# First full raw-Bass version of the layernorm, gated recurrence and top-2 expert kernel, with five hand-synchronised engine streams and float32r hi/lo matmuls

A Trainium2 kernel in raw Bass, reviewed for correctness before it was run.

## The reference

~~~python
import numpy as np
import jax
import jax.numpy as jnp
def _softmax(x, axis=-1):
    return jax.nn.softmax(x, axis=axis)
def _gelu(x):
    return jax.nn.gelu(x, approximate=True)
def _silu(x):
    return jax.nn.silu(x)
def _sigmoid(x):
    return jax.nn.sigmoid(x)
def _layernorm(x, axis=-1, eps=1e-05):
    m = jnp.mean(x, axis=axis, keepdims=True)
    v = jnp.var(x, axis=axis, keepdims=True)
    return (x - m) / jnp.sqrt(v + eps)
def _scatter_add(tgt, idx, src, axis=0):
    return tgt.at[idx].add(src)
def _segment_sum(src, seg, n):
    return jax.ops.segment_sum(src, seg, n)
kernel_name = 'mk_recurrent_d1_jaxref_r2_0768df'
def setup_inputs(seed: int=0):
    np.random.seed(seed)
    _w = jnp.asarray
    def _L0_attn_setup():
        import jax, jax.numpy as jnp
        import numpy as np
        B, T, D, R = (8, 1024, 1024, 4)
        key = jax.random.key(seed)
        ks = jax.random.split(key, 9)
        u = jax.random.normal(ks[0], (B, T, D), dtype=jnp.float32)
        a = 3.0 + 0.2 * jax.random.uniform(ks[1], (D,), dtype=jnp.float32)
        b = 0.02 * jax.random.normal(ks[2], (D,), dtype=jnp.float32)
        c = 0.02 * jax.random.normal(ks[3], (D,), dtype=jnp.float32)
        d = 0.02 * jax.random.normal(ks[4], (D,), dtype=jnp.float32)
        gate_w = jax.random.normal(ks[5], (D, D), dtype=jnp.float32) / np.float32(np.sqrt(D))
        gate_b = jnp.zeros((D,), dtype=jnp.float32)
        d_lr_u = 0.02 * jax.random.normal(ks[6], (D, R), dtype=jnp.float32)
        d_lr_v = 0.02 * jax.random.normal(ks[7], (R, D), dtype=jnp.float32)
        return {'u': u, 'a': a, 'b': b, 'c': c, 'd': d, 'gate_w': gate_w, 'gate_b': gate_b, 'd_lr_u': d_lr_u, 'd_lr_v': d_lr_v}
    _L0_attn_in = _L0_attn_setup()
    def _L0_ffn_setup():
        import jax, jax.numpy as jnp
        import numpy as np
        TOP_K = 2
        key = jax.random.key(seed)
        ks = jax.random.split(key, 5)
        B, S, D, INTER, E = (4, 1024, 1024, 1024, 8)
        x = jax.random.normal(ks[0], (B, S, D), dtype=jnp.float32)
        w1 = jax.random.normal(ks[1], (INTER, D), dtype=jnp.float32) * (1.0 / np.sqrt(D))
        w3 = jax.random.normal(ks[2], (INTER, INTER), dtype=jnp.float32) * (1.0 / np.sqrt(INTER))
        w2 = jax.random.normal(ks[3], (D, INTER), dtype=jnp.float32) * (1.0 / np.sqrt(INTER))
        wr = jax.random.normal(ks[4], (E, D), dtype=jnp.float32) * (1.0 / np.sqrt(D))
        return {'x': x, 'w1': w1, 'w3': w3, 'w2': w2, 'wr': wr}
    _L0_ffn_in = _L0_ffn_setup()
    _d = {'L0_attn_u': _L0_attn_in['u'], 'L0_attn_a': _L0_attn_in['a'], 'L0_attn_b': _L0_attn_in['b'], 'L0_attn_c': _L0_attn_in['c'], 'L0_attn_d': _L0_attn_in['d'], 'L0_attn_gate_w': _L0_attn_in['gate_w'], 'L0_attn_gate_b': _L0_attn_in['gate_b'], 'L0_attn_d_lr_u': _L0_attn_in['d_lr_u'], 'L0_attn_d_lr_v': _L0_attn_in['d_lr_v'], 'L0_ffn_w1': _L0_ffn_in['w1'], 'L0_ffn_w3': _L0_ffn_in['w3'], 'L0_ffn_w2': _L0_ffn_in['w2'], 'L0_ffn_wr': _L0_ffn_in['wr']}
    _x0 = _d['L0_attn_u']
    _d['L0_attn_u'] = jax.random.normal(jax.random.fold_in(jax.random.key(seed), 1), (4, 1024, 1024), dtype=_x0.dtype)
    del _x0
    return _d
def reference(L0_attn_u, L0_attn_a, L0_attn_b, L0_attn_c, L0_attn_d, L0_attn_gate_w, L0_attn_gate_b, L0_attn_d_lr_u, L0_attn_d_lr_v, L0_ffn_w1, L0_ffn_w3, L0_ffn_w2, L0_ffn_wr):
    def _L0_attn_ref(u, a, b, c, d, gate_w, gate_b, d_lr_u, d_lr_v):
        import jax, jax.numpy as jnp
        import numpy as np
        B, T, D, R = (8, 1024, 1024, 4)
        Bs, Ts, Ds = u.shape
        rank = d_lr_u.shape[1]
        g = jax.nn.sigmoid(jnp.einsum('btd,ed->bte', u, gate_w) + gate_b)
        u_g = u * g
        aa = jnp.tanh(a)
        u_mean = jnp.mean(u_g, axis=1, keepdims=True)
        d_lr = u_mean @ d_lr_u @ d_lr_v / max(1.0, float(rank))
        d_eff = d + d_lr
        G = jnp.cumprod(jnp.broadcast_to(aa, (Ts, Ds)), axis=0)
        bu = b * u_g
        G_safe = G.at[0].set(jnp.maximum(G[0], 1e-06))
        z = bu / G_safe
        s = G * jnp.cumsum(z, axis=1)
        y = c * s + d_eff * u_g
        return y
    def _L0_ffn_ref(x, w1, w3, w2, wr):
        import jax, jax.numpy as jnp
        import numpy as np
        TOP_K = 2
        B, S, D = x.shape
        xr = x.reshape(-1, D)
        route_probs = jax.nn.softmax(xr @ wr.T, axis=-1)
        routes_k, indices_k = jax.lax.top_k(route_probs, TOP_K)
        gates = routes_k / jnp.sum(routes_k, axis=-1, keepdims=True)
        h = jax.nn.silu(xr @ w1.T)
        h = jax.nn.silu(h @ w3.T)
        h = h @ w2.T
        out = jnp.zeros_like(xr)
        for k in range(TOP_K):
            out = out.at[indices_k[:, k]].add(gates[:, k:k + 1] * h)
        return out.reshape(B, S, D)
    x = L0_attn_u
    xn = _layernorm(x, axis=-1)
    s = _L0_attn_ref(xn, L0_attn_a, L0_attn_b, L0_attn_c, L0_attn_d, L0_attn_gate_w, L0_attn_gate_b, L0_attn_d_lr_u, L0_attn_d_lr_v)
    g = _silu(_L0_ffn_ref(xn, L0_ffn_w1, L0_ffn_w3, L0_ffn_w2, L0_ffn_wr))
    x = x + s * g
    return x
_drawn_inputs = setup_inputs
def setup_inputs(seed=0):
    import zlib
    import numpy as np
    out = dict(_drawn_inputs(seed))
    spreads = {'L0_attn_gate_b': (0.0, 0.8)}
    factors = {'L0_attn_a': 8.0,
     'L0_attn_b': 8.0,
     'L0_attn_c': 8.0,
     'L0_attn_gate_w': 4.385,
     'L0_attn_d_lr_u': 8.0,
     'L0_attn_d_lr_v': 8.0,
     'L0_ffn_w1': 7.842,
     'L0_ffn_w3': 2.955,
     'L0_ffn_wr': 8.0}
    for name, (base, spread) in spreads.items():
        noise = np.random.default_rng([zlib.crc32(name.encode()), seed]).standard_normal(out[name].shape)
        drawn = base * np.exp(spread * noise) if base else spread * noise
        out[name] = jnp.asarray(drawn.astype(out[name].dtype))
    for name, factor in factors.items():
        out[name] = (out[name] * factor).astype(out[name].dtype)
    return out
~~~

## The kernel

A first version; none has passed the check yet.

The reference scatters every token's FFN result into rows 0 to 7, so only eight output rows differ from x. The kernel copies all other rows, runs the gate over the first sequence for its mean, and reduces the second FFN layer with a token-by-expert matrix before applying w2. The gate, w1, w3 and w2 matmuls split each operand into float32r high and low parts and sum three products to keep near-fp32 accuracy. One `plan()` list gives all engines the same step order, and semaphores with counted waits order a three-slot load ring, eight PSUM banks and reused SBUF tiles.

~~~python
from contextlib import ExitStack
import concourse.bass as bass
from concourse import mybir
P = 128
D = 1024
KT = D // P
TOK = 4096
SEQ = 1024
CH = 512
NCH = TOK // CH
TPC = CH // P
E = 8
RANK = 4
EPS = 1e-5
SLOTS = 3
F32 = mybir.dt.float32
F32R = mybir.dt.float32r
U32 = mybir.dt.uint32
ALU = mybir.AluOpType
ACT = mybir.ActivationFunctionType
AX = mybir.AxisListType
CA, CB, CC, CD, CG, CU, CV, CW, CN = 0, 8, 16, 24, 32, 40, 72, 104, 168
class Waiter:
    def __init__(self, eng):
        self.eng = eng
        self.seen = {}
    def __call__(self, sem, value):
        if value > self.seen.get(id(sem), 0):
            self.seen[id(sem)] = value
            self.eng.wait_ge(sem, value)
def plan():
    visits = []
    for t in range(TPC):
        visits.append((t, "X", False))
    for t in range(TPC, 2 * TPC):
        visits.append((t, "H", False))
    for t in range(TPC, TOK // P):
        visits.append((t, "X", True))
    weights = [(m, k) for m in ("g", "w1", "w3", "w2") for k in range(KT)]
    groups, steps = [], []
    second = []
    def mm(*g):
        groups.append(g)
        steps.append(("MM", len(groups) - 1))
        if g[0] == "L2":
            second.append(len(groups) - 1)
    def s(*a):
        steps.append(a)
    s("XA", 0)
    for v in range(TPC):
        if v + 1 < TPC:
            s("XA", v + 1)
        s("XB", v)
        s("XT", v)
    for k in range(KT):
        s("W", k)
    for e in range(KT):
        if e == 0:
            s("XA", TPC)
        if e % 2 == 0:
            s("XB", TPC + e // 2)
            if e < 6:
                s("XA", TPC + e // 2 + 1)
        mm("G", 0, e)
        if e % 2 == 0:
            s("XT", TPC + e // 2)
        else:
            s("W", KT + e // 2)
    for e in range(KT):
        mm("G", 1, e)
        if e % 2 == 0:
            s("W", KT + 4 + e // 2)
    for c in range(NCH):
        nxt = 2 * TPC + c * TPC
        for f in range(KT):
            if f == KT - 1 and c + 1 < NCH:
                s("XA", nxt)
            mm("L1", c, f)
            if c == 0:
                s("W", 2 * KT + f)
                if f < 4:
                    s(f"AT{f}", 0)
            if f == 0 and c > 0:
                s("PH", 8 * c - 1)
            if f == 4:
                s("LG", c)
            if f == 5:
                s("RA", c)
            if f == 6:
                s("RB", c)
        for j in range(TPC):
            if c + 1 < NCH:
                s("XB", nxt + j)
                if j + 1 < TPC:
                    s("XA", nxt + j + 1)
            for h in range(2):
                mm("L2", c, j, h)
                if j + h > 0:
                    s("PH", 8 * c + 2 * j + h - 1)
                if h == 0 and c + 1 < NCH:
                    s("XT", nxt + j)
                if c + 1 == NCH:
                    s("W", 3 * KT + 2 * j + h)
                    if j == 2:
                        s("Y8", h)
    s("PH", 8 * NCH - 1)
    s("FIN", 0)
    return visits, weights, groups, second, steps
def program(nc, x, gwT, w1T, w3T, w2T, small, out):
    visits, weights, groups, second, steps = plan()
    gat = {g: n for n, g in enumerate(groups)}
    items = [(s[0], s[1]) for s in steps if s[0] in ("XA", "W")]
    ring_of = {it: n for n, it in enumerate(items)}
    w_dram = {"g": gwT, "w1": w1T, "w3": w3T, "w2": w2T}
    t_need = [2 * TPC] + [2 * TPC * (c + 2) for c in range(1, NCH)]
    with ExitStack() as ctx:
        def sb(name, shape, dt=F32):
            return ctx.enter_context(nc.sbuf_tensor(name, shape, dt))
        def sem(name):
            return ctx.enter_context(nc.semaphore(name))
        W1h, W1l = sb("W1h", [P, KT, D], F32R), sb("W1l", [P, KT, D], F32R)
        W3h, W3l = sb("W3h", [P, KT, D], F32R), sb("W3l", [P, KT, D], F32R)
        Xh, Xl = sb("Xh", [P, KT, CH], F32R), sb("Xl", [P, KT, CH], F32R)
        Hh, Hl = sb("Hh", [P, KT, CH], F32R), sb("Hl", [P, KT, CH], F32R)
        ring = sb("ring", [P, SLOTS, D])
        xn = sb("xn", [P, D])
        tmp = sb("tmp", [P, 2, CH])
        h2h, h2l = sb("h2h", [P, CH], F32R), sb("h2l", [P, CH], F32R)
        lg16 = sb("lg16", [16, CH])
        cst = sb("cst", [P, CN])
        ident = sb("ident", [P, P])
        ones = sb("ones", [P, P])
        two = sb("two", [16, E])
        iota = sb("iota", [P, E])
        wrr = sb("wrr", [P, KT, 2 * E], F32R)
        st = sb("st", [P, 2, 12])
        mv = sb("mv", [P, 2, 2])
        ve = sb("ve", [P, 2])
        rs = sb("rs", [P, 2])
        mhalf = sb("mhalf", [P, 1])
        L = sb("L", [P, TPC, E])
        m8 = sb("m8", [P, TPC, E])
        ix = sb("ix", [P, TPC, E], U32)
        ixf = sb("ixf", [P, TPC, 2])
        dl = sb("dl", [P, TPC])
        th = sb("th", [P, TPC])
        g12 = sb("g12", [P, 2, TPC])
        Pa = sb("Pa", [P, TPC, E])
        Pb = sb("Pb", [P, TPC, E])
        Pr = sb("Pr", [P, TPC, 2 * E], F32R)
        hb = sb("hb", [P, KT])
        aa = sb("aa", [P, KT])
        us = sb("us", [P, 2, KT])
        um = sb("um", [P, KT])
        pr = sb("pr", [P, KT, RANK])
        prs = sb("prs", [P, RANK])
        rr = sb("rr", [P, RANK])
        de = sb("de", [P, KT])
        ug8 = sb("ug8", [P, KT, E])
        Gt = sb("Gt", [P, KT, E])
        Gi = sb("Gi", [P, KT, E])
        y = sb("y", [P, KT, E])
        oh, ol = (h[:, 0:KT * E].rearrange("p (k e) -> p k e", e=E) for h in (h2h, h2l))
        main = [ctx.enter_context(nc.psum_tensor(f"main{i}", [P, CH], F32)) for i in range(3)]
        tb = [ctx.enter_context(nc.psum_tensor(f"tb{i}", [P, CH], F32)) for i in range(2)]
        lgp = ctx.enter_context(nc.psum_tensor("lgp", [P, CH], F32))
        acc = [ctx.enter_context(nc.psum_tensor(f"acc{i}", [P, CH], F32)) for i in range(2)]
        s_ld = [sem(f"s_ld{i}") for i in range(SLOTS)]
        s_st = [sem(f"s_st{i}") for i in range(SLOTS)]
        s_cp = sem("s_cp")
        s_cst = sem("s_cst")
        s_id = sem("s_id")
        s_po = sem("s_po")
        s_hb = sem("s_hb")
        s_wrh = sem("s_wrh")
        s_wr = sem("s_wr")
        s_dv = sem("s_dv")
        s_mv = sem("s_mv")
        s_rs = sem("s_rs")
        s_xn = sem("s_xn")
        s_T = sem("s_T")
        s_thi = sem("s_thi")
        s_tlo = sem("s_tlo")
        s_whi = sem("s_whi")
        s_wlo = sem("s_wlo")
        s_mm = sem("s_mm")
        s_ev = sem("s_ev")
        s_lo = sem("s_lo")
        s_ph = sem("s_ph")
        s_lg = sem("s_lg")
        s_lge = sem("s_lge")
        s_lgt = sem("s_lgt")
        s_lgc = sem("s_lgc")
        s_dl = sem("s_dl")
        s_th = sem("s_th")
        s_p = sem("s_p")
        s_um = sem("s_um")
        s_ra = sem("s_ra")
        s_att = sem("s_att")
        s_y = sem("s_y")
        s_yt = sem("s_yt")
        s_ye = sem("s_ye")
        s_x8 = sem("s_x8")
        s_f = sem("s_f")
        s_fa = sem("s_fa")
        s_fv = sem("s_fv")
        s_out = sem("s_out")
        NI, NV, NW = len(items), len(visits), len(weights)
        slot_of = [n % SLOTS for n in range(NI)]
        x8_slot, a16_slot, fin_slot = [(NI + i) % SLOTS for i in range(3)]
        a16 = ring[0:16, a16_slot, :]
        x8 = ring[0:E, x8_slot, :]
        fin = ring[0:E, fin_slot, :]
        y8 = xn[0:E, :]
        def loaded(wait, it):
            n = ring_of[it]
            wait(s_ld[n % SLOTS], 16 * (n // SLOTS + 1))
        def dest(v):
            t, where, _ = visits[v]
            hi, lo = (Xh, Xl) if where == "X" else (Hh, Hl)
            return hi, lo, (t % TPC) * P
        def w_dst(w):
            m, k = weights[w]
            hi, lo = (W1h, W1l) if m in ("w1", "w2") else (W3h, W3l)
            return hi[:, k, :], lo[:, k, :]
        def gate_x(c):
            return (Xh, Xl) if c == 0 else (Hh, Hl)
        block = ctx.enter_context(nc.Block())
        @block.sync
        def _(eng):
            wait = Waiter(eng)
            stored = [0] * SLOTS
            def store(n):
                kind, i = items[n]
                if kind != "XA" or not visits[i][2]:
                    return
                t = visits[i][0]
                loaded(wait, items[n])
                eng.dma_start(out[t * P:(t + 1) * P, :], ring[:, slot_of[n], :]).then_inc(s_st[slot_of[n]], 16)
                stored[slot_of[n]] += 16
            def free(n):
                if n < SLOTS:
                    return
                kind, i = items[n - SLOTS] if n - SLOTS < NI else (None, 0)
                if kind == "XA":
                    wait(s_xn, i + 1)
                    if stored[n % SLOTS]:
                        wait(s_st[n % SLOTS], stored[n % SLOTS])
                elif kind == "W":
                    wait(s_wlo, i + 1)
            for n in range(NI):
                free(n)
                kind, i = items[n]
                if kind == "XA":
                    t = visits[i][0]
                    src = x[t * P:(t + 1) * P, :]
                else:
                    m, k = weights[i]
                    src = w_dram[m][k * P:(k + 1) * P, :]
                eng.dma_start(ring[:, slot_of[n], :], src).then_inc(s_ld[slot_of[n]], 16)
                if n >= 1:
                    store(n - 1)
                if (kind, i) == ("W", 2 * KT - 1):
                    eng.dma_start(out[E:CH, :], x[E:CH, :]).then_inc(s_cp, 16)
            store(NI - 1)
            free(NI)
            eng.dma_start(x8, x[0:E, :]).then_inc(s_x8, 16)
            for h in range(2):
                wait(s_f, 3 + h)
                eng.dma_start(out[0:E, h * CH:(h + 1) * CH], fin[:, h * CH:(h + 1) * CH]).then_inc(s_out, 16)
            wait(s_cp, 16)
            for q in range(SLOTS):
                wait(s_st[q], stored[q])
            wait(s_out, 32)
        @block.gpsimd
        def _(eng):
            wait = Waiter(eng)
            eng.memset(ident[:, :], 0.0).then_inc(s_po, 1)
            eng.memset(ones[:, :], 1.0).then_inc(s_id, 1)
            eng.memset(two[:, :], 0.0).then_inc(s_po, 1)
            eng.memset(mhalf[:, :], -0.5).then_inc(s_po, 1)
            wait(s_po, 2)
            eng.affine_select(out=ident[:, :], in_=ident[:, :], compare_op=ALU.not_equal, fill=1.0,
                              base=0, pattern=[[-1, P]], channel_multiplier=1).then_inc(s_id, 1)
            eng.affine_select(out=two[:, :], in_=two[:, :], compare_op=ALU.not_equal, fill=1.0,
                              base=0, pattern=[[-1, E]], channel_multiplier=1).then_inc(s_po, 1)
            wait(s_po, 4)
            eng.affine_select(out=two[:, :], in_=two[:, :], compare_op=ALU.not_equal, fill=1.0,
                              base=-E, pattern=[[-1, E]], channel_multiplier=1).then_inc(s_id, 1)
            eng.iota(iota[:, :], pattern=[[1, E]], base=0, channel_multiplier=0,
                     allow_small_or_imprecise_dtypes=True).then_inc(s_id, 1)
            n = 4
            for v in range(NV):
                b = v % 2
                wait(s_mv, v + 1)
                eng.tensor_scalar(ve[:, b:b + 1], mv[:, b, 1:2], EPS, None, ALU.add).then_inc(s_po, 1)
                n += 1
                wait(s_po, n)
                eng.tensor_tensor(rs[:, b:b + 1], ve[:, b:b + 1], mhalf[:, :], ALU.pow).then_inc(s_rs, 1)
        @block.scalar
        def _(eng):
            wait = Waiter(eng)
            eng.dma_start(cst[:, :], small).then_inc(s_cst, 16)
            wait(s_cst, 16)
            eng.activation(hb[:, :], cst[:, CG:CG + KT], ACT.Copy, scale=0.5).then_inc(s_hb, 1)
            eng.activation(aa[:, :], cst[:, CA:CA + KT], ACT.Tanh).then_inc(s_hb, 1)
            eng.activation(wrr[:, :, 0:E], cst[:, CW:CW + KT * E].rearrange("p (k e) -> p k e", e=E),
                           ACT.Copy).then_inc(s_wrh, 1)
            for kind, i in steps:
                if kind == "W":
                    m, k = weights[i]
                    loaded(wait, (kind, i))
                    if m == "w3":
                        wait(s_mm, gat[("G", 1, KT - 1)] + 1)
                    if m == "w2":
                        wait(s_mm, gat[("L1", NCH - 1, KT - 1)] + 1)
                    eng.activation(w_dst(i)[0], ring[:, slot_of[ring_of[(kind, i)]], :], ACT.Copy).then_inc(s_whi, 1)
                elif kind == "XT":
                    hi, lo, t0 = dest(i)
                    for h in range(2):
                        wait(s_T, 2 * i + h + 1)
                        eng.activation(hi[:, 4 * h:4 * h + 4, t0:t0 + P],
                                       tb[h][:, :].rearrange("p (k t) -> p k t", t=P), ACT.Copy).then_inc(s_thi, 1)
                elif kind == "MM":
                    g = groups[i]
                    wait(s_mm, i + 1)
                    if i >= 2:
                        wait(s_lo, i - 1)
                    ps = main[i % 3][:, :]
                    if g[0] == "G":
                        e = g[2]
                        wait(s_hb, 1)
                        eng.activation(tmp[:, i % 2, :], ps, ACT.Tanh, bias=hb[:, e:e + 1], scale=0.5).then_inc(s_ev, 1)
                        continue
                    eng.activation(tmp[:, i % 2, :], ps, ACT.Silu)
                    if g[0] == "L1":
                        hi = Hh[:, g[2], :]
                    else:
                        hi = h2h[:, :]
                        wait(s_ph, second.index(i))
                    eng.activation(hi, ps, ACT.Silu).then_inc(s_ev, 1)
                elif kind == "LG":
                    wait(s_lg, i + 1)
                    eng.activation(lg16[:, :], lgp[0:16, :], ACT.Copy).then_inc(s_lge, 1)
                elif kind == "RB":
                    wait(s_dl, i + 1)
                    eng.activation(th[:, :], dl[:, :], ACT.Tanh, scale=0.5).then_inc(s_th, 1)
                elif kind == "Y8":
                    wait(s_yt, i + 1)
                    eng.activation(y8[:, i * CH:(i + 1) * CH], lgp[0:E, :], ACT.Copy).then_inc(s_ye, 1)
                elif kind == "FIN":
                    wait(s_ph, 8 * NCH)
                    wait(s_wlo, NW)
                    eng.activation(a16[:, 0:CH], acc[0][0:16, :], ACT.Copy).then_inc(s_fa, 1)
                    wait(s_f, 1)
                    eng.activation(oh, lgp[:, 0:KT * E].rearrange("p (k e) -> p k e", e=E),
                                   ACT.Copy).then_inc(s_fa, 1)
                    for h in range(2):
                        wait(s_mm, len(groups) + h + 1)
                        eng.activation(tmp[0:E, h, :], main[h][0:E, :], ACT.Silu).then_inc(s_fa, 1)
        @block.tensor
        def _(eng):
            wait = Waiter(eng)
            wait(s_id, 4)
            def three(ps, sh, sl, mh, ml, first, last):
                eng.matmul(ps, sh, mh, start=first, stop=False)
                eng.matmul(ps, sh, ml, start=False, stop=False)
                return eng.matmul(ps, sl, mh, start=False, stop=last)
            for kind, i in steps:
                if kind == "XT":
                    wait(s_xn, i + 1)
                    for h in range(2):
                        if i >= 1:
                            wait(s_tlo, 2 * i + h - 1)
                        for q in range(4):
                            k = 4 * h + q
                            mm = eng.transpose(tb[h][:, q * P:(q + 1) * P], xn[:, k * P:(k + 1) * P], ident[:, :])
                        mm.then_inc(s_T, 1)
                elif kind == "MM":
                    g = groups[i]
                    ps = main[i % 3][:, :]
                    if i >= 3:
                        wait(s_ev, i - 2)
                    if g[0] == "G":
                        wait(s_tlo, 2 * TPC * (g[1] + 1))
                    elif g[0] == "L1":
                        wait(s_tlo, t_need[g[1]])
                    for k in range(KT):
                        first, last = k == 0, k == KT - 1
                        if g[0] == "G":
                            mh, ml = gate_x(g[1])
                            e = g[2]
                            wait(s_wlo, k + 1)
                            mm = three(ps, W3h[:, k, e * P:(e + 1) * P], W3l[:, k, e * P:(e + 1) * P],
                                       mh[:, k, :], ml[:, k, :], first, last)
                        elif g[0] == "L1":
                            f = g[2]
                            wait(s_wlo, KT + k + 1)
                            mm = three(ps, W1h[:, k, f * P:(f + 1) * P], W1l[:, k, f * P:(f + 1) * P],
                                       Xh[:, k, :], Xl[:, k, :], first, last)
                        else:
                            c, j, h = g[1:]
                            wait(s_wlo, 2 * KT + k + 1)
                            wait(s_lo, gat[("L1", c, k)] + 1)
                            mm = three(ps, Hh[:, k, j * P:(j + 1) * P], Hl[:, k, j * P:(j + 1) * P],
                                       W3h[:, k, h * CH:(h + 1) * CH], W3l[:, k, h * CH:(h + 1) * CH], first, last)
                    mm.then_inc(s_mm, 1)
                elif kind == "PH":
                    c, j, h = groups[second[i]][1:]
                    wait(s_p, c + 1)
                    wait(s_lo, second[i] + 1)
                    eng.matmul(acc[h][0:16, :], Pr[:, j, :], h2h[:, :], start=(i < 2), stop=False)
                    eng.matmul(acc[h][0:16, :], Pr[:, j, :], h2l[:, :], start=False,
                               stop=(i >= 8 * NCH - 2)).then_inc(s_ph, 1)
                elif kind == "AT1":
                    wait(s_um, 1)
                    eng.matmul(lgp[:, 0:RANK], ones[:, :], prs[:, :], start=True, stop=True).then_inc(s_ra, 1)
                elif kind == "LG":
                    wait(s_wr, 1)
                    wait(s_att, 1)
                    if i >= 1:
                        wait(s_lgc, i)
                    for k in range(KT):
                        eng.matmul(lgp[0:16, :], wrr[:, k, :], Xh[:, k, :], start=(k == 0), stop=False)
                        mm = eng.matmul(lgp[0:16, :], wrr[:, k, :], Xl[:, k, :], start=False, stop=(k == KT - 1))
                    mm.then_inc(s_lg, 1)
                elif kind == "RA":
                    wait(s_lge, i + 1)
                    for j in range(TPC):
                        mm = eng.matmul(lgp[:, j * E:(j + 1) * E], lg16[:, j * P:(j + 1) * P], two[:, :],
                                        start=True, stop=True)
                    mm.then_inc(s_lgt, 1)
                elif kind == "Y8":
                    wait(s_y, 1)
                    wait(s_lgc, NCH)
                    if i:
                        wait(s_ye, i)
                    for q in range(4):
                        mm = eng.matmul(lgp[0:E, q * P:(q + 1) * P], y[:, 4 * i + q, :], ident[:, :],
                                        start=True, stop=True)
                    mm.then_inc(s_yt, 1)
                elif kind == "FIN":
                    wait(s_fa, 1)
                    wait(s_fv, 1)
                    wait(s_ye, 2)
                    for k in range(KT):
                        mm = eng.matmul(lgp[:, k * E:(k + 1) * E], a16[:, k * P:(k + 1) * P], two[:, :],
                                        start=True, stop=True)
                    mm.then_inc(s_f, 1)
                    wait(s_ev, len(groups))
                    wait(s_fa, 2)
                    wait(s_wlo, NW)
                    for h in range(2):
                        ps = main[h][0:E, :]
                        cols = slice(h * CH, (h + 1) * CH)
                        for k in range(KT):
                            eng.matmul(ps, oh[:, k, :], W1h[:, k, cols], start=(k == 0), stop=False)
                            eng.matmul(ps, oh[:, k, :], W1l[:, k, cols], start=False, stop=False)
                        wait(s_fv, 2)
                        for k in range(KT):
                            mm = eng.matmul(ps, ol[:, k, :], W1h[:, k, cols], start=False, stop=(k == KT - 1))
                        mm.then_inc(s_mm, 1)
        @block.vector
        def _(eng):
            wait = Waiter(eng)
            count = [0]
            def link(ins):
                count[0] += 1
                ins.then_inc(s_dv, 1)
                wait(s_dv, count[0])
            def tt(o, a, b, op):
                return eng.tensor_tensor(o, a, b, op)
            wait(s_wrh, 1)
            tt(wrr[:, :, E:2 * E], cst[:, CW:CW + KT * E].rearrange("p (k e) -> p k e", e=E),
               wrr[:, :, 0:E].bitcast(F32), ALU.subtract).then_inc(s_wr, 1)
            def attention():
                wait(s_ra, 1)
                link(eng.tensor_copy(rr[:, :], lgp[:, 0:RANK]))
                dv = cst[:, CV:CV + KT * RANK].rearrange("p (k r) -> p k r", r=RANK)
                link(tt(pr[:, :, :], dv, rr[:, :].unsqueeze(1).to_broadcast([P, KT, RANK]), ALU.mult))
                link(eng.tensor_reduce(de[:, :], pr[:, :, :], AX.X, ALU.add))
                link(eng.scalar_tensor_tensor(de[:, :], de[:, :], 1.0 / max(1.0, float(RANK)), cst[:, CD:CD + KT],
                                              ALU.mult, ALU.add))
                wait(s_hb, 2)
                link(eng.tensor_copy(Gt[:, :, 0], aa[:, :]))
                for t in range(1, E):
                    link(tt(Gt[:, :, t], Gt[:, :, t - 1], aa[:, :], ALU.mult))
                link(eng.tensor_copy(Gi[:, :, :], Gt[:, :, :]))
                link(eng.tensor_scalar(Gi[:, :, 0], Gt[:, :, 0], 1e-6, None, ALU.max))
                link(eng.reciprocal(Gi[:, :, :], Gi[:, :, :]))
                def col(c0):
                    return cst[:, c0:c0 + KT].unsqueeze(2).to_broadcast([P, KT, E])
                link(tt(y[:, :, :], ug8[:, :, :], col(CB), ALU.mult))
                link(tt(y[:, :, :], y[:, :, :], Gi[:, :, :], ALU.mult))
                for t in range(1, E):
                    link(tt(y[:, :, t], y[:, :, t], y[:, :, t - 1], ALU.add))
                link(tt(y[:, :, :], y[:, :, :], Gt[:, :, :], ALU.mult))
                link(tt(y[:, :, :], y[:, :, :], col(CC), ALU.mult))
                link(tt(ug8[:, :, :], ug8[:, :, :], de[:, :].unsqueeze(2).to_broadcast([P, KT, E]), ALU.mult))
                tt(y[:, :, :], y[:, :, :], ug8[:, :, :], ALU.add).then_inc(s_y, 1)
            for kind, i in steps:
                if kind == "XA":
                    b = i % 2
                    src = ring[:, slot_of[ring_of[(kind, i)]], :]
                    loaded(wait, (kind, i))
                    eng.bn_stats(st[:, b, 0:6], src[:, 0:CH])
                    link(eng.bn_stats(st[:, b, 6:12], src[:, CH:D]))
                    eng.bn_aggr(mv[:, b, :], st[:, b, :]).then_inc(s_mv, 1)
                elif kind == "XB":
                    b = i % 2
                    wait(s_rs, i + 1)
                    if i:
                        wait(s_T, 2 * i)
                    eng.tensor_scalar(xn[:, :], ring[:, slot_of[ring_of[("XA", i)]], :], mv[:, b, 0:1], rs[:, b:b + 1],
                                      ALU.subtract, ALU.mult).then_inc(s_xn, 1)
                elif kind == "XT":
                    hi, lo, t0 = dest(i)
                    for h in range(2):
                        wait(s_thi, 2 * i + h + 1)
                        tt(lo[:, 4 * h:4 * h + 4, t0:t0 + P], tb[h][:, :].rearrange("p (k t) -> p k t", t=P),
                           hi[:, 4 * h:4 * h + 4, t0:t0 + P].bitcast(F32), ALU.subtract).then_inc(s_tlo, 1)
                elif kind == "W":
                    wait(s_whi, i + 1)
                    hi, lo = w_dst(i)
                    tt(lo, ring[:, slot_of[ring_of[(kind, i)]], :], hi.bitcast(F32), ALU.subtract).then_inc(s_wlo, 1)
                elif kind == "MM":
                    g = groups[i]
                    if g[0] == "G":
                        c, e = g[1:]
                        hi, lo = gate_x(c)
                        wait(s_tlo, 2 * TPC * (c + 1))
                        link(tt(lgp[:, :], hi[:, e, :].bitcast(F32), lo[:, e, :].bitcast(F32), ALU.add))
                        wait(s_ev, i + 1)
                        ins = eng.scalar_tensor_tensor(lgp[:, :], tmp[:, i % 2, :], 1.0, lgp[:, :], ALU.add, ALU.mult,
                                                       accum_out=us[:, c, e:e + 1])
                        ins.then_inc(s_lo, 1)
                        wait(s_lo, i + 1)
                        if c == 0:
                            link(eng.tensor_scalar(ug8[:, e, :], lgp[:, 0:E], 0.5, None, ALU.mult))
                        continue
                    wait(s_ev, i + 1)
                    hi, lo = (Hh[:, g[2], :], Hl[:, g[2], :]) if g[0] == "L1" else (h2h[:, :], h2l[:, :])
                    tt(lo, tmp[:, i % 2, :], hi.bitcast(F32), ALU.subtract).then_inc(s_lo, 1)
                elif kind == "AT0":
                    link(tt(um[:, :], us[:, 0, :], us[:, 1, :], ALU.add))
                    link(eng.tensor_scalar(um[:, :], um[:, :], 0.5 / SEQ, None, ALU.mult))
                    du = cst[:, CU:CU + KT * RANK].rearrange("p (k r) -> p k r", r=RANK)
                    link(tt(pr[:, :, :], du, um[:, :].unsqueeze(2).to_broadcast([P, KT, RANK]), ALU.mult))
                    eng.tensor_reduce(prs[:, :], pr[:, :, :].rearrange("p k r -> p r k"), AX.X, ALU.add).then_inc(s_um, 1)
                elif kind == "AT2":
                    attention()
                    tt(um[:, :], um[:, :], um[:, :], ALU.mult).then_inc(s_att, 1)
                elif kind == "RA":
                    wait(s_lgt, i + 1)
                    eng.tensor_copy(L[:, :, :], lgp[:, 0:TPC * E].rearrange("p (j e) -> p j e", e=E)).then_inc(s_lgc, 1)
                    wait(s_lgc, i + 1)
                    for j in range(TPC):
                        ins = eng.max(m8[:, j, :], L[:, j, :])
                    link(ins)
                    for j in range(TPC):
                        eng.max_index(ix[:, j, :], m8[:, j, :], L[:, j, :])
                    tt(dl[:, :], m8[:, :, 0], m8[:, :, 1], ALU.subtract).then_inc(s_dl, 1)
                    wait(s_dl, i + 1)
                    link(eng.tensor_copy(ixf[:, :, :], ix[:, :, 0:2]))
                elif kind == "RB":
                    wait(s_th, i + 1)
                    eng.tensor_scalar(g12[:, 0, :], th[:, :], 0.5, 0.5, ALU.mult, ALU.add)
                    link(eng.tensor_scalar(g12[:, 1, :], th[:, :], -0.5, 0.5, ALU.mult, ALU.add))
                    for j in range(TPC):
                        for r, o in ((0, Pa), (1, Pb)):
                            ins = eng.tensor_scalar(o[:, j, :], iota[:, :], ixf[:, j, r:r + 1], g12[:, r, j:j + 1],
                                                    ALU.is_equal, ALU.mult)
                    link(ins)
                    link(tt(Pa[:, :, :], Pa[:, :, :], Pb[:, :, :], ALU.add))
                    link(eng.tensor_copy(Pr[:, :, 0:E], Pa[:, :, :]))
                    tt(Pr[:, :, E:2 * E], Pa[:, :, :], Pr[:, :, 0:E].bitcast(F32), ALU.subtract).then_inc(s_p, 1)
                elif kind == "FIN":
                    wait(s_ph, 8 * NCH)
                    eng.tensor_copy(a16[:, CH:D], acc[1][0:16, :]).then_inc(s_fv, 1)
                    wait(s_fa, 2)
                    tt(ol, lgp[:, 0:KT * E].rearrange("p (k e) -> p k e", e=E), oh.bitcast(F32),
                       ALU.subtract).then_inc(s_fv, 1)
                    wait(s_x8, 16)
                    for h in range(2):
                        cols = slice(h * CH, (h + 1) * CH)
                        wait(s_fa, 3 + h)
                        link(tt(fin[:, cols], tmp[0:E, h, :], y8[:, cols], ALU.mult))
                        tt(fin[:, cols], fin[:, cols], x8[:, cols], ALU.add).then_inc(s_f, 1)
def kernel(**inputs):
    import numpy as np
    import concourse.bacc as bacc
    from concourse.bass_utils import run_bass_kernel_spmd
    nc = bacc.Bacc("TRN2", target_bir_lowering=False, num_devices=1, dynamic_dma_scratch_size=1024)
    t = {k: np.asarray(v) for k, v in inputs.items()}
    def rows(v):
        return np.ascontiguousarray(v.reshape(KT, P, -1).transpose(1, 0, 2).reshape(P, -1))
    small = np.concatenate(
        [rows(t["L0_attn_" + n]) for n in ("a", "b", "c", "d", "gate_b", "d_lr_u")]
        + [rows(t["L0_attn_d_lr_v"].T), rows(t["L0_ffn_wr"].T)], axis=1)
    arrays = {
        "x": np.ascontiguousarray(t["L0_attn_u"].reshape(TOK, D)),
        "gwT": np.ascontiguousarray(t["L0_attn_gate_w"].T),
        "w1T": np.ascontiguousarray(t["L0_ffn_w1"].T),
        "w3T": np.ascontiguousarray(t["L0_ffn_w3"].T),
        "w2T": np.ascontiguousarray(t["L0_ffn_w2"].T),
        "small": np.ascontiguousarray(small),
    }
    args = [nc.dram_tensor(n, a.shape, mybir.dt.from_np(a.dtype), kind="ExternalInput").ap() for n, a in arrays.items()]
    out = nc.dram_tensor("out", (TOK, D), F32, kind="ExternalOutput").ap()
    program(nc, *args, out)
    r = run_bass_kernel_spmd(nc, [arrays], core_ids=[0])
    return r.results[0]["out"].reshape(t["L0_attn_u"].shape)
~~~

## The check

The check is the build for the chip, then a run in the instruction-level simulator with its race detector on. The run must end, and the outputs must be finite and agree with the reference within bounds. The ways it can end:

A. it passes
B. a data race: two accesses to the same memory (SBUF, PSUM or DRAM) that nothing orders, a PSUM bank conflict among them
C. a semaphore race: a wait that different increments can meet, or an increment or clear that is not ordered with a wait and can change what the wait sees
D. deadlock or hang: instructions wait on each other for ever, whether the build finds the cycle, the simulator stops, or the run times out
E. NaN or inf turns up in an output or on the way
F. wrong values: finite, but they differ from the reference by more than the check allows
G. a read of memory that was never written or still holds another tile's data, or an access out of bounds
H. the build refuses the kernel: no space, an operand or instruction that the hardware rules do not allow, or a check of the builder such as low-precision accumulation
I. the chip stops the program with an error

## The review, before the run

**Final handshake on `s_f` (least trusted).** Every increment of `s_f` in the program:
- The tensor engine's FIN does `mm.then_inc(s_f, 1)` once, after the eight `lgp` matmuls. The count is 1, and the scalar engine's `wait(s_f, 1)` consumes it.
- The vector engine's FIN loop ends each half with `tt(fin[:, cols], fin[:, cols], x8[:, cols], ALU.add).then_inc(s_f, 1)`. The count goes to 2, then 3.
- The `link(...)` in that loop increments `s_dv`. The two closing matmul groups increment `s_mm`. Neither touches `s_f`.

The total is 3. The sync engine does `wait(s_f, 3 + h)` for h = 0 and 1, so it waits for 3 and then 4. The first wait passes, one half late. The second can never pass, so columns 512 to 1023 of rows 0 to 7 are never stored and the sync stream never ends. The `3 + h` form is right for `s_fa`, which ACT raises twice before its loop (a16, `oh`). `s_f` has only one increment before its loop, so it needs `2 + h`.

**Load ring.** There are 36 visits and 32 weight rows, so NI = 68. `free(n)` waits on `s_xn` plus the pending store, or on `s_wlo`, for item n-3. In step order each of those consumers precedes the load that needs it, for example XB4 before XA6. The final slots are x8 = 2, a16 = 0, fin = 1. The a16 writes follow W30 through `s_lo` and `s_ph`, or through `s_wlo`. Safe.

**`main`, `tmp`, `h2h`, `Hh`.** The tensor engine waits `s_ev` ≥ i-2 before reusing `main[i % 3]`. ACT waits `s_lo` ≥ i-1 before reusing `tmp[:, i % 2]`. `wait(s_ph, second.index(i))` guards `h2h`. L1(0,f) overwrites `Hh[:, f]` at group 16+f, when `s_lo` ≥ 15+f; the vector engine's gate read of it was group 8+f. Safe.

**Transposes.** XB waits `s_T` ≥ 2i before rewriting `xn`. The tensor engine waits `s_tlo` ≥ 2i+h-1 before rewriting `tb[h]`. `t_need[1]` = 24 equals two increments for each of 12 visits. ACT overwrites `Xh` only after transposes that follow L1 and LG in tensor-engine order. Safe.

**`lgp` bank.** The chain is gate scratch, `s_um`, `s_ra`, `s_att`, then LG/`s_lg`/`s_lge`/`s_lgt`/`s_lgc`, with Y8 and FIN behind `s_lgc` = 8 and `s_ye` = 2. No two engines touch it unordered. PSUM uses 3+2+1+2 = 8 banks, exactly full. The `acc` banks each open once, for i < 2.

**Same-engine dependencies.** Vector read-after-write pairs go through `link` or a wait on their own semaphore, except `mv`, which is ordered through Pool by the wait on `s_rs`. The Pool chain waits on `s_po` between `ve` and `rs`. `hb` is waited on by ACT itself.

**Weights.** w3 overwrites the gate weights only after the last G group. w2 overwrites w1 only after L1(7,7). FIN waits `s_wlo` = 32.

**Numerics.** The gate as (1+tanh)/2, the normalised top-2 as a sigmoid of the logit gap, and the mean as 0.5/SEQ all match the reference. The `two` matrix correctly sums hi and lo rows. Moving w2 after the expert reduction is exact algebra.

**Build space.** Large tiles take 218 KiB per partition and small ones about 4.7 KiB. The Trainium skill's SBUF page gives 224 KiB active. If the 1024-byte DMA scratch is a per-partition figure, roughly 200 to 350 bytes remain before any builder constants. This is tight, and it is the main way the build could fail before the run.

Chances: A 1%, B 4%, C 2%, D 81%, E 1%, F 1%, G 1%, H 8%, I 1%.

Forecast: D

## The result

The version deadlocked.

~~~text
DeadlockException: Deadlock detected!
simulate(): machine quiescent with 5 timeline(s) still parked — deadlock:
  core 0 I-275: parked on SemWait { wait: SyncWait { sync_type: semaphore, id: 140, ant_name: Some("s_f"), wait_mode: sem_ge_imm, wait_value: Some(4), wait_reg: None }, receive_overhead_ns: 0 }
  core 0 I-7059: parked on SemWait { wait: SyncWait { sync_type: semaphore, id: 97, ant_name: Some("barrier_Pool_Activation_PE_DVE_SP_release"), wait_mode: sem_ge_imm, wait_value: Some(1), wait_reg: None }, receive_overhead_ns: 4 }
  core 0 I-7061: parked on SemWait { wait: SyncWait { sync_type: semaphore, id: 97, ant_name: Some("barrier_Pool_Activation_PE_DVE_SP_release"), wait_mode: sem_ge_imm, wait_value: Some(1), wait_reg: None }, receive_overhead_ns: 12 }
  core 0 I-7063: parked on SemWait { wait: SyncWait { sync_type: semaphore, id: 97, ant_name: Some("barrier_Pool_Activation_PE_DVE_SP_release"), wait_mode: sem_ge_imm, wait_value: Some(1), wait_reg: None }, receive_overhead_ns: 11 }
  core 0 I-7067: parked on SemWait { wait: SyncWait { sync_type: semaphore, id: 96, ant_name: Some("barrier_Pool_Activation_PE_DVE_SP_gather"), wait_mode: sem_ge_imm, wait_value: Some(4), wait_reg: None }, receive_overhead_ns: 8 }
  Core 0: SP is stuck at I-275 (DMACopy, kernel.py:270): s_f (Sem140) is 3 and must be >= 4. Everything found on this core that adds to it has run; DVE I-7052 (TensorTensor, kernel.py:472) is the last in program order.
  Core 0: ACT is stuck at I-7059 (EventSemaphore, just after kernel.py:360): barrier_Pool_Activation_PE_DVE_SP_release (Sem97) is 0 and must be >= 1. PL I-7068 (EventSemaphore) would add 4, but comes 1 instruction after I-7067, where PL is stuck.
  Core 0: DVE is stuck at I-7063 (EventSemaphore, just after kernel.py:472): barrier_Pool_Activation_PE_DVE_SP_release (Sem97) is 0 and must be >= 1. PL I-7068 (EventSemaphore) would add 4, but comes 1 instruction after I-7067, where PL is stuck.
  Core 0: PE is stuck at I-7061 (EventSemaphore, just after kernel.py:461): barrier_Pool_Activation_PE_DVE_SP_release (Sem97) is 0 and must be >= 1. PL I-7068 (EventSemaphore) would add 4, but comes 1 instruction after I-7067, where PL is stuck.
  Core 0: PL is stuck at I-7067 (EventSemaphore, just after kernel.py:299): barrier_Pool_Activation_PE_DVE_SP_gather (Sem96) is 3 and must be >= 4. SP I-7064 (Drain, just after kernel.py:270) would add 1, but comes 3 instructions after I-275, where SP is stuck.
~~~

## The repair

A later version passed the same check. Against the failing version:

~~~diff
--- before.py
+++ after.py
@@ -266,7 +266,7 @@
             free(NI)
             eng.dma_start(x8, x[0:E, :]).then_inc(s_x8, 16)
             for h in range(2):
-                wait(s_f, 3 + h)
+                wait(s_f, 2 + h)
                 eng.dma_start(out[0:E, h * CH:(h + 1) * CH], fin[:, h * CH:(h + 1) * CH]).then_inc(s_out, 16)
             wait(s_cp, 16)
             for q in range(SLOTS):
~~~

## Why

**The fault.** The sync stream's last two DMAs store `fin`, each behind a wait on `s_f`:

`wait(s_f, 3 + h)`

With h = 0 and 1 it asks for 3, then 4. The program raises `s_f` only three times:

- The tensor engine's FIN raises it once, with `mm.then_inc(s_f, 1)` after the `lgp` matmuls.
- The vector engine's FIN loop raises it twice, with `tt(fin[:, cols], fin[:, cols], x8[:, cols], ALU.add).then_inc(s_f, 1)`.

**Order of events.** In sync code order the waiter comes after the `x8` load and before `wait(s_cp, 16)`. The three increments lie in other streams, in this order:

1. The tensor engine brings `s_f` to 1. This meets `wait(s_f, 1)` in the scalar engine, which writes `oh` and brings `s_fa` to 2.
2. The two Silu activations bring `s_fa` to 3 and 4, and each releases one trip of the vector loop.
3. Trip h = 0 brings `s_f` to 2. Nothing waits for that value.
4. Trip h = 1 brings it to 3. The first sync wait passes, so the first half is stored one half late.
5. The second sync wait asks for 4, and no increment is left.

The tool says the same: "s_f (Sem140) is 3 and must be >= 4. Everything found on this core that adds to it has run". The parked instruction I-275 is the second store, because only h = 1 gives a wait value of 4. DVE I-7052 is the vector stream's last `s_f` increment, so it is trip h = 1. The wait is not part of a cycle: no instruction holds the missing increment.

**The other four parked engines are consequences.** ACT, DVE and PE have run past their last kernel lines and wait for the closing barrier's release. PL would raise that release at I-7068, one instruction after I-7067. At I-7067 it waits for a gather count of 4 and has 3. The missing one is SP's Drain I-7064, which comes after I-275 in SP's order. So SP holds up PL, and PL holds up the other three.

**The repair.** One line changes, to `wait(s_f, 2 + h)`, so the waits are 2 and 3. This cures the fault and does not merely silence the check. The vector trips cannot run before the tensor engine's increment, because `s_fa` reaches 3 only after the scalar engine's `wait(s_f, 1)`. Hence 2 means exactly that columns 0 to 511 of `fin` are written, and 3 that both halves are. Neither store can read `fin` early. The diff touches nothing else, and the later version passed.

**Not settled.** The failing run says nothing of the output values, since it stopped before the second store. The passing result covers them only for the repaired version. Neither version was run on a chip.

## On a chip

The fault would do harm on a chip too: the sync engine would wait for a fourth increment that no instruction makes, columns 512 to 1023 of rows 0 to 7 would not be stored, and the execute would time out. This rests on the increments in the code and on the Trainium skill's page "Debugging Trainium Hangs", which names unsatisfiable semaphore waits as a cause of hangs; it was not run on a chip.

## The review in hindsight

The review was right, in both the letter and the line. The deciding step was to list every increment of `s_f` over all five streams, get 3, and set that against the values 3 and 4 that `wait(s_f, 3 + h)` takes. It also checked what might have supplied a fourth: `link` raises `s_dv`, and the last matmul groups raise `s_mm`. Its prediction that the first wait passes one half late follows from the same count, and its `2 + h` is the repair that passed.

One wording is loose. It says the scalar engine's `wait(s_f, 1)` "consumes" the first increment. A `wait_ge` takes nothing from the count; the run ended with `s_f` at 3, all three increments still in it. The review's own arithmetic treats the count correctly.

The 8% on the build came mainly from a space estimate of a few hundred spare bytes. The failing version reached the simulator, so it did fit.

## What to carry to other kernels

For each semaphore, list every increment in every stream, loop trips included, and compare the total with the largest value any wait asks for. Do this above all where one semaphore serves two purposes, as `s_f` did for a matmul result and for finished output halves, and where a similar neighbour such as `s_fa` starts its loop from a different base. When several engines are parked, look first for the one stopped inside the kernel's own code; in this run the engines at the closing barrier were waiting for it, directly or through PL.
